# A change to a kernel

A Trainium2 kernel in Tile for eight cores. Each change is traced through the code before it is run; then its result is given, and at the end why.

## The inputs

From the reference program:

~~~python
kernel_name = 'mk_conv_seq_d1_conv_nhwc256_r2_4ada1e'
~~~

The reference program's inputs, by name, type and shape, before any split over the cores:

~~~text
x: bfloat16 [16, 32, 32, 128]
L0_conv_ln_gamma: bfloat16 [128]
L0_conv_ln_beta: bfloat16 [128]
L0_conv_mlp_w1: bfloat16 [32, 4]
L0_conv_mlp_b1: bfloat16 [32]
L0_conv_mlp_w2: bfloat16 [4, 32]
L0_conv_mlp_b2: bfloat16 [4]
L0_conv_in_w: bfloat16 [256, 128]
L0_conv_in_b: bfloat16 [256]
L0_conv_gru_wih_f: bfloat16 [384, 256]
L0_conv_gru_whh_f: bfloat16 [384, 128]
L0_conv_gru_bih_f: bfloat16 [384]
L0_conv_gru_bhh_f: bfloat16 [384]
L0_conv_gru_wih_b: bfloat16 [384, 256]
L0_conv_gru_whh_b: bfloat16 [384, 128]
L0_conv_gru_bih_b: bfloat16 [384]
L0_conv_gru_bhh_b: bfloat16 [384]
L0_conv_out_w: bfloat16 [128, 256]
L0_conv_out_b: bfloat16 [128]
~~~

## The kernel

This version passes the check below.

~~~python
import numpy as np
import ml_dtypes
import concourse.bass as bass
import concourse.tile as tile
from concourse import mybir
from concourse.libnrt import PhysicalAddress, get_dma_mask_from_physical, logical_to_physical_core_id
from contextlib import ExitStack
F32, BF16, F16, I32, I16 = mybir.dt.float32, mybir.dt.bfloat16, mybir.dt.float16, mybir.dt.int32, mybir.dt.int16
AF = mybir.ActivationFunctionType
ALU = mybir.AluOpType
AX = mybir.AxisListType.X
L, K, NCH, G = 16, 20, 64, 2
NG = 70
NC = {"f": 64, "b": 65}
DEL = 14
PIECES = {7: (0, [6, 7]), 9: (1, [4, 5, 8, 9]), 11: (2, [2, 3, 10, 11]), 13: (3, [0, 1, 12, 13]), 15: (4, [14, 15])}
PHI = {
    "f": dict(Rx=(-510, -59), Rq=(-371, 142), Ru=(-312, 463), HNx=(-510, -249), HNq=(-279, -123), HNu=(-200, 623), Zx=(-23, -188), Zh=(75, 667), Nx=(871, 1096), NI=(1081, 1153), r=(441, 1875), z=(1390, 2282), n=(1682, 2747), t=(788, 1192), q=(854, 1607), u=(1262, 1963), h=(1399, 2208)),
    "b": dict(Rx=(124, 565), Rq=(372, 600), Ru=(561, 662), HNx=(-413, -87), HNq=(564, -30), HNu=(587, 664), Zx=(568, 687), Zh=(775, 932), Nx=(1133, 1476), NI=(1203, 1526), r=(1483, 2138), z=(1636, 2338), n=(1757, 2769), t=(1116, 1382), q=(1144, 1633), u=(1978, 2085), h=(2070, 2674)),
    "o": dict(om0=(400, 1086), om1=(1161, 1178), oe0=(800, 2509), oe1=(1561, 3558)),
}
NEEDS = {
    "Rq": [("Rx", 0), ("q", -1)], "Ru": [("Rq", 0), ("Rx", 0), ("u", -1)], "HNq": [("HNx", 0), ("q", -1)],
    "HNu": [("HNq", 0), ("HNx", 0), ("u", -1)], "Zh": [("Zx", 0), ("h", -1)], "NI": [("Nx", 0), ("t", 0)],
    "r": [("Ru", 0), ("Rx", 0)], "z": [("Zh", 0), ("Zx", 0)], "n": [("NI", 0)], "t": [("HNu", 0), ("HNx", 0), ("r", 0)],
    "q": [("z", 0), ("h", -1)], "u": [("z", 0), ("n", 0)], "h": [("u", 0), ("q", 0)],
    "Rx": [("n", -1)], "Nx": [("r", 0)], "Zx": [("z", -1)], "HNx": [("t", -1)],
}
def input_shard_spec():
    return {"x": (("core_a", "core_b", "hbm"), None, None, None)}
def _consts():
    p = np.arange(128)
    i, row, half = p % 2, p // 4, (p // 2) % 2
    srow = np.zeros((128, 32), np.float32)
    srow[p, row] = 1
    edge = np.zeros((128, 32), np.float32)
    for r in range(1, 31):
        edge[row == r + 1, r] = 1
        edge[row == r - 1, r] = -1
    mask = np.zeros((128, 2, 2, 16), np.float32)
    mask[p, i, half, :] = 1
    R = np.zeros((32, 34), np.float32)
    src = np.clip((np.arange(32, dtype=np.float32) + 0.5) * np.float32(34 / 32) - 0.5, 0, 33)
    i0 = np.floor(src).astype(int)
    i1 = np.minimum(i0 + 1, 33)
    w = src - i0
    R[np.arange(32), i0] += 1 - w
    R[np.arange(32), i1] += w
    P = np.zeros((34, 32), np.float32)
    P[np.arange(1, 33), np.arange(32)] = 1
    P[0, 1] = 1
    P[33, 30] = 1
    AT = np.zeros((128, 32), np.float32)
    AT[:32] = (R @ P).T
    wv = np.full(32, 3.0, np.float32)
    wv[[0, 31]] = 2
    W = np.zeros((128, 32), np.float32)
    W[:32] = np.outer(wv, wv) / 9.0 / 1024.0
    e127 = np.zeros((128, 128), np.float32)
    e127[0, 127] = 1
    pack = np.concatenate([srow, edge, mask.reshape(128, 64), AT, -AT, W], axis=1).astype(np.float32)
    idb = np.concatenate([np.eye(128), e127], axis=1).astype(ml_dtypes.bfloat16)
    return pack, idb
def kernel(tc, ins, outs):
    nc = tc.nc
    x, out = ins["x"], outs[0]
    P = lambda n: ins["L0_conv_" + n]
    pack, idb = _consts()
    packT = nc.inline_tensor(pack, name="c_pack")
    idbT = nc.inline_tensor(idb, name="c_idb")
    V, S, T, GP = nc.vector, nc.scalar, nc.tensor, nc.gpsimd
    PS = bass.MemoryType.PSUM
    fl = lambda ap: ap.rearrange("p a b -> p (a b)")
    with ExitStack() as es:
        per = es.enter_context(tc.tile_pool(name="per", bufs=1))
        wrk = es.enter_context(tc.tile_pool(name="wrk", bufs=3))
        S.preload_act_table(AF.Sqrt)
        xh = per.tile([128, 16, 128], BF16, name="xh")
        xq = x[:, :, :, :].flatten().rearrange("(i c t e) -> i c t e", i=2, c=64, t=16)
        nc.sync.dma_start(out=xh[0:128:2], in_=xq[0])
        nc.scalar.dma_start(out=xh[1:128:2], in_=xq[1])
        wih, whh, brow = {}, {}, {}
        for d in "fb":
            wih[d] = per.tile([128, 3, 256], BF16, name="wih" + d)
            whh[d] = per.tile([128, 3, 128], BF16, name="whh" + d)
            brow[d] = per.tile([1, 768], BF16, name="brow" + d)
        inw = per.tile([128, 2, 128], BF16, name="inw")
        oww = per.tile([128, 256], BF16, name="oww")
        idt = per.tile([128, 256], BF16, name="idt")
        identb, e127 = idt[:, 0:128], idt[0:1, 128:256]
        cp = per.tile([128, 224], F32, name="cp")
        gcol = per.tile([128, 1], BF16, name="gcol")
        gb = per.tile([128, 2, 128], BF16, name="gb")
        inb = per.tile([128, 2], BF16, name="inb")
        w1 = per.tile([32, 32, 4], BF16, name="w1")
        b1 = per.tile([1, 32], BF16, name="b1")
        w2 = per.tile([32, 4], BF16, name="w2")
        b2 = per.tile([1, 4], BF16, name="b2")
        ob = per.tile([128, 128], BF16, name="ob")
        row = lambda n: P(n)[:].rearrange("(a k) -> a k", a=1)
        with nc.allow_non_contiguous_dma(reason="small parameter rows"):
            nc.sync.dma_start(out=idt[:], in_=idbT[:, :])
            GP.dma_start(out=gcol[:], in_=P("ln_gamma")[:].rearrange("(p k) -> p k", k=1))
            nc.scalar.dma_start(out=wih["f"][:], in_=P("gru_wih_f")[:, :].rearrange("(k p) d -> p k d", p=128))
            nc.sync.dma_start(out=wih["b"][:], in_=P("gru_wih_b")[:, :].rearrange("(k p) d -> p k d", p=128))
            nc.sync.dma_start(out=inw[:], in_=P("in_w")[:, :].rearrange("(k p) c -> p k c", p=128))
            GP.dma_start(out=gb[:, 0, :], in_=P("ln_gamma")[:].partition_broadcast(128))
            GP.dma_start(out=gb[:, 1, :], in_=P("ln_beta")[:].partition_broadcast(128))
            GP.dma_start(out=cp[:], in_=packT[:, :])
            nc.sync.dma_start(out=whh["f"][:], in_=P("gru_whh_f")[:, :].rearrange("(k p) d -> p k d", p=128))
            nc.sync.dma_start(out=whh["b"][:], in_=P("gru_whh_b")[:, :].rearrange("(k p) d -> p k d", p=128))
            GP.dma_start(out=inb[:], in_=P("in_b")[:].rearrange("(k p) -> p k", p=128))
            nc.sync.dma_start(out=oww[:], in_=P("out_w")[:, :])
            for d in "fb":
                GP.dma_start(out=brow[d][:, 0:384], in_=row("gru_bih_" + d))
                GP.dma_start(out=brow[d][:, 384:768], in_=row("gru_bhh_" + d))
            nc.sync.dma_start(out=w1[:].rearrange("p a b -> p (a b)"), in_=P("mlp_w1")[:, :].flatten().partition_broadcast(32))
            nc.sync.dma_start(out=b1[:], in_=row("mlp_b1"))
            nc.sync.dma_start(out=w2[:], in_=P("mlp_w2")[:, :].rearrange("a b -> b a"))
            nc.sync.dma_start(out=b2[:], in_=row("mlp_b2"))
            GP.dma_start(out=ob[:], in_=P("out_b")[:].partition_broadcast(128))
        srow, edge, msk = cp[:, 0:32], cp[:, 32:64], cp[:, 64:128].rearrange("p (a b) -> p a b", a=4)
        AT, nAT, Wt = cp[0:32, 128:160], cp[0:32, 160:192], cp[0:32, 192:224]
        WxT, WhT, WhN, wT = {}, {}, {}, {}
        for d in "fb":
            wT[d] = per.tile([128, 2, 384], F16, name="wT" + d)
            WxT[d] = per.tile([128, 512], F16, name="WxT" + d)
            WhT[d] = per.tile([128, 384], F16, name="WhT" + d)
            WhN[d] = per.tile([128, 256], F16, name="WhN" + d)
        sb = lambda nm, shp, dt=F32: per.tile(shp, dt, name=nm)
        WoT = sb("WoT", [128, 2, 128], F16)
        ident16 = sb("ident16", [128, 128], F16)
        ones = sb("ones", [1, 128])
        o32 = sb("o32", [32, 128])
        dgx = sb("dgx", [128, 2, 32])
        xT = sb("xT", [128, 16, 64, G], F16)
        xD = sb("xD", [128, 16, 64, G], F16)
        xS = sb("xS", [128, 16, NG, G], F16)
        xnh = sb("xnh", [128, 16, 128], F16)
        xr = sb("xr", [128, 16, 128], BF16)
        V.memset(xnh[:, :, 127:128], 1.0)
        V.memset(ones[:], 1.0)
        V.memset(o32[:], 1.0)
        V.memset(dgx[:], 0.0)
        V.memset(xS[:, :, 0:2, :], 0.0)
        V.memset(xS[:, :, 66:NG, :], 0.0)
        E = mybir.EngineType
        flag = sb("flag", [128, G], I16)
        def mkD(t, n=1, step=1, e=V):
            sl = bass.ds(t, n, step=step) if n > 1 else slice(t, t + 1)
            src_ = xT[:].rearrange("p a (r l h) i -> p l h a r i", r=2, l=16, h=2)[:, sl].bitcast(I32)
            e.tensor_tensor(
                xD[:, sl].rearrange("p l (h a r) i -> p l h a r i", h=2, a=16).bitcast(I32),
                src_, xT[:, sl].rearrange("p l (h a r) i -> p l h a r i", h=2, a=16).bitcast(I32), ALU.bitwise_xor)
        def select(t, n=1, step=1, e=V):
            sl = bass.ds(t, n, step=step) if n > 1 else slice(t, t + 1)
            e.scalar_tensor_tensor(
                xS[:, sl, 2:66, :].bitcast(I32), xD[:, sl].bitcast(I32), flag[:].bitcast(I32), xT[:, sl].bitcast(I32),
                ALU.bitwise_and, ALU.bitwise_xor)
        with tc.tile_pool(name="pp", bufs=3, space=PS) as pp, tc.tile_pool(name="pt", bufs=3, space=PS) as pt, tc.tile_pool(name="pg", bufs=2, space=PS) as pg, tc.manual_schedule(engines={E.PE, E.Activation, E.DVE}):
            X = sb("X", [128, 2, 128])
            X16 = sb("X16", [128, 2, 128], F16)
            xb2 = sb("xb2", [128, 2])
            junk = sb("junk", [128, 128])
            for k2 in range(2):
                GP.tensor_tensor(X[:, k2, :], inw[:, k2, :], gb[:, 0, :], ALU.mult)
                GP.tensor_scalar(X16[:, k2, 0:127], X[:, k2, 0:127], X[:, k2, 127:128], None, ALU.subtract)
            w1c = sb("w1c", [32, 3, 32])
            b1f = sb("b1f", [1, 32])
            w2d = sb("w2d", [32, 2, 3])
            b2d = sb("b2d", [1, 2, 3])
            w1h = sb("w1h", [32, 32])
            GP.tensor_scalar(w1h[:], w1[:, :, 2], 0.5, None, ALU.mult)
            GP.tensor_tensor(w1c[:, 0, :], w1h[:], w1[:, :, 0], ALU.add)
            GP.tensor_tensor(w1c[:, 1, :], w1h[:], w1[:, :, 1], ALU.add)
            GP.tensor_copy(w1c[:, 2, :], w1[:, :, 3])
            GP.tensor_copy(b1f[:], b1[:])
            for src_, dst_, np_ in ((w2, w2d, 32), (b2, b2d, 1)):
                for i in range(2):
                    GP.tensor_tensor(dst_[:, i, 0:1], src_[:, 1:2], src_[:, 0:1], ALU.subtract)
                    GP.tensor_tensor(dst_[:, i, 1:3], src_[:, 1:2].to_broadcast([np_, 2]), src_[:, 2:4], ALU.subtract)
            gs_ps = pg.tile([128, 16, 1], F32, name="gs_ps", tag="pg")
            def raw(b):
                ps = pt.tile([128, 4, 128], F32, name="psr", tag="pt")
                for j in range(4):
                    T.matmul(ps[:, j, :], xh[:, b * 4 + j, :], identb, start=True, stop=True)
                S.copy(xr[:, b * 4 : b * 4 + 4, :], ps[:])
            def gam(b):
                for t in range(b * 4, b * 4 + 4):
                    T.matmul(gs_ps[:, t, :], xr[:, t, :], gcol[:], start=True, stop=True)
            pst = {}
            def wtr(d, k2):
                ps = pp.tile([128, 512], F32, name="ps", tag="pp")
                for k3 in range(3):
                    T.matmul(ps[:, k3 * 128 : k3 * 128 + 128], wih[d][:, k3, k2 * 128 : k2 * 128 + 128], identb, start=True, stop=True)
                pst[d, k2] = ps
            def wev(d, k2):
                S.copy(wT[d][:, k2, :], pst[d, k2][:, 0:384])
            def htr(d):
                ps = pt.tile([128, 512], F32, name="ps", tag="pt")
                for k3 in range(3):
                    T.matmul(ps[:, k3 * 128 : k3 * 128 + 128], whh[d][:, k3, :], identb, start=True, stop=True)
                di = "fb".index(d)
                T.matmul(ps[:, 384:512], oww[:, di * 128 : di * 128 + 128], identb, start=True, stop=True)
                pst[d, "h"] = ps
            def hev(d):
                S.copy(WhT[d][:], pst[d, "h"][:, 0:384])
                S.copy(WoT[:, "fb".index(d), :], pst[d, "h"][:, 384:512])
            def wxb(d):
                ps = pp.tile([128, 512], F32, name="ps", tag="pp")
                br = brow[d]
                T.matmul(ps[:, 0:384], e127, br[:, 0:384], start=True, stop=False)
                T.matmul(ps[:, 0:256], e127, br[:, 384:640], start=False, stop=False)
                T.matmul(ps[:, 384:512], e127, br[:, 640:768], start=False, stop=False)
                pst[d, "x"] = ps
            def wxm(d):
                ps = pst[d, "x"]
                T.matmul(ps[:, 0:384], X16[:, 0, :], wT[d][:, 0, :], start=False, stop=False)
                T.matmul(ps[:, 0:384], X16[:, 1, :], wT[d][:, 1, :], start=False, stop=True)
            def wxe(d):
                S.copy(WxT[d][:], pst[d, "x"][:])
            for b in range(4):
                raw(b)
            st = sb("st", [128, 16, 6])
            for t in range(16):
                V.bn_stats(st[:, t, :], xh[:, t, :])
            gam(0)
            gam(1)
            wtr("f", 0)
            gam(2)
            gam(3)
            wtr("f", 1)
            wev("f", 0)
            wev("f", 1)
            wtr("b", 0)
            wev("b", 0)
            wtr("b", 1)
            htr("f")
            htr("b")
            s2, df, vs, rstd, nmr = (sb(n, [128, 16]) for n in ("s2", "df", "vs", "rstd", "nmr"))
            V.tensor_tensor(df[:], st[:, :, 1], st[:, :, 4], ALU.subtract)
            V.tensor_tensor(vs[:], st[:, :, 2], st[:, :, 5], ALU.add)
            V.tensor_tensor(s2[:], st[:, :, 1], st[:, :, 4], ALU.add)
            V.scalar_tensor_tensor(df[:], df[:], 0.25, df[:], ALU.mult, ALU.mult)
            V.tensor_scalar(vs[:], vs[:], 1.0 / 128, 1e-5, ALU.mult, ALU.add)
            V.tensor_tensor(vs[:], vs[:], df[:], ALU.add)
            S.activation(rstd[:], vs[:], AF.Sqrt)
            S.preload_act_table(AF.Sigmoid)
            V.tensor_copy(ident16[:], identb)
            gsum = sb("gsum", [128, 1])
            V.tensor_reduce(gsum[:], gb[:, 0, :], AX, ALU.add)
            for k2 in range(2):
                V.tensor_tensor_reduce(junk[:], inw[:, k2, :], gb[:, 1, :], 1.0, 0.0, ALU.mult, ALU.add, xb2[:, k2 : k2 + 1])
            V.tensor_scalar(gsum[:], gsum[:], -0.5, None, ALU.mult)
            V.reciprocal(rstd[:], rstd[:])
            gray = sb("gray", [128, 16])
            V.scalar_tensor_tensor(gray[:], s2[:], gsum[:], gs_ps[:, :, 0], ALU.mult, ALU.add)
            V.scalar_tensor_tensor(nmr[:], s2[:], -0.5, rstd[:], ALU.mult, ALU.mult)
            V.scalar_tensor_tensor(gray[:], gray[:], 1.0 / 128, rstd[:], ALU.mult, ALU.mult)
            V.tensor_tensor(X16[:, :, 127], xb2[:], inb[:], ALU.add)
            gx = sb("gx", [128, 4, 16])
            V.tensor_tensor(gx[:], msk, gray[:].rearrange("p (a b) -> p a b", a=1).to_broadcast([128, 4, 16]), ALU.mult)
            gxi = gx[:].rearrange("p (i h) t -> p i (h t)", i=2)
            V.tensor_tensor(dgx[:, :, 1:31], gxi[:, :, 2:32], gxi[:, :, 0:30], ALU.subtract)
            def norm(t, e):
                if e == "a":
                    S.activation(xnh[:, t, 0:127], xh[:, t, 0:127], AF.Identity, bias=nmr[:, t : t + 1], scale=rstd[:, t : t + 1])
                else:
                    (V if e == "v" else GP).tensor_scalar(xnh[:, t, 0:127], xh[:, t, 0:127], rstd[:, t : t + 1], nmr[:, t : t + 1], ALU.mult, ALU.add)
            psx = {}
            def tr(b):
                psx[b] = pt.tile([128, 4, 128], F32, name="psx", tag="pt")
                for j in range(4):
                    T.matmul(psx[b][:, j, :], xnh[:, b * 4 + j, :], ident16[:], start=True, stop=True)
            def ev(b, e):
                o_ = xT[:, b * 4 : b * 4 + 4].rearrange("p a c i -> p a (c i)")
                if e == "a":
                    S.copy(o_, psx[b][:])
                else:
                    V.tensor_copy(o_, psx[b][:])
            for t in (10, 11, 12, 13, 14, 15):
                norm(t, "p")
            wxb("f")
            wxm("f")
            D_ps = pg.tile([32, 2, 2, 32], F32, name="D_ps", tag="pg")
            for i in range(2):
                T.matmul(D_ps[:, 1, i, :], gxi[:, i, :], edge, start=True, stop=True)
            T.matmul(D_ps[:, 0, :, :], srow, dgx[:], start=True, stop=True)
            wev("b", 1)
            D = sb("D", [32, 2, 2, 32])
            S.activation(D[:], D_ps[:], AF.Abs)
            wxe("f")
            for t in range(10):
                norm(t, "v")
            tr(0)
            ev(0, "a")
            hev("f")
            hev("b")
            G_ps = pg.tile([32, 6, 32], F32, name="G_ps", tag="pg")
            T.matmul(G_ps[:, 0:2, :], AT, D[:, 0, :, :], start=True, stop=True)
            for i in range(2):
                T.matmul(G_ps[:, 2 + i, :], D[:, 1, i, :], AT, start=True, stop=True)
            for i in range(2):
                T.matmul(G_ps[:, 4 + i, :], AT, D[:, 0, i, :], start=True, stop=False)
                T.matmul(G_ps[:, 4 + i, :], D[:, 1, i, :], nAT, start=False, stop=True)
            Gw = sb("Gw", [32, 6, 32])
            V.tensor_tensor(Gw[:], G_ps[:], Wt.rearrange("p (a b) -> p a b", a=1).to_broadcast([32, 6, 32]), ALU.mult)
            Ssc = sb("Ssc", [32, 6])
            V.tensor_reduce(Ssc[:], Gw[:], AX, ALU.add, apply_absolute_value=True)
            tr(1)
            tr(2)
            h1_ps = pg.tile([32, G], F32, name="h1_ps", tag="pg")
            T.matmul(h1_ps[:], b1f[:], ones[:, 0:2], start=True, stop=False)
            for q in range(3):
                T.matmul(h1_ps[:], w1c[:, q, :], Ssc[:, 2 * q : 2 * q + 2], start=False, stop=(q == 2))
            lg_ps = pg.tile([128, G, 3], F32, name="lg_ps", tag="pg")
            T.matmul(lg_ps[:], ones[:], b2d[:], start=True, stop=False)
            tr(3)
            wxb("b")
            ev(1, "v")
            ev(2, "a")
            ev(3, "a")
            h1e = sb("h1e", [32, G, 3])
            V.scalar_tensor_tensor(h1e[:], h1_ps[:].rearrange("p (a b) -> p a b", b=1).to_broadcast([32, 2, 3]), 0.0, w2d[:], ALU.max, ALU.mult)
            T.matmul(lg_ps[:], o32[:], h1e[:], start=False, stop=True)
            wxm("b")
            wxe("b")
            lgt = sb("lgt", [128, G])
            lgm = sb("lgm", [128, G])
            V.tensor_scalar(lgt[:], lg_ps[:, :, 0], 0.0, -1.0, ALU.is_gt, ALU.mult)
            V.tensor_reduce(lgm[:], lg_ps[:, :, 1:3], AX, ALU.min)
            V.scalar_tensor_tensor(flag[:], lgm[:], 0.0, lgt[:], ALU.is_ge, ALU.mult)
            mkD(1, 2, 11)
            select(1, 2, 11)
            fb, nfb = sb("fb", [128, 1, 2], F16), sb("nfb", [128, 1, 2], F16)
            GP.tensor_scalar(fb[:, 0, :], flag[:], -1.0, None, ALU.mult)
            GP.tensor_scalar(nfb[:, 0, :], flag[:], 1.0, None, ALU.add)
            for t in (14, 15, 11, 2, 10, 3, 9, 4, 8, 5, 7, 6):
                tv = wrk.tile([128, 64, 2], F16, name="tv")
                th = wrk.tile([128, 64, 2], F16, name="th")
                GP.tensor_tensor(th[:], xT[:, t], nfb[:].to_broadcast([128, 64, 2]), ALU.mult)
                GP.tensor_tensor(tv[:].rearrange("p (h a r) i -> p h a r i", h=2, a=16),
                    xT[:].rearrange("p a (r l h) i -> p l h a r i", r=2, l=16, h=2)[:, t],
                    fb[:].rearrange("p (x y z) i -> p x y z i", x=1, y=1).to_broadcast([128, 2, 16, 2, 2]), ALU.mult)
                lastsel = GP.tensor_tensor(xS[:, t, 2:66, :], th[:], tv[:], ALU.add)
        def xsend():
            for arm in tc.SwitchCoreId([mybir.EngineType.Pool], n=128):
                rank = arm.logical % 8
                me = logical_to_physical_core_id(arm.logical, arm.node_id_4, trn_type="TRN2")
                dst = logical_to_physical_core_id(arm.logical - rank, arm.node_id_4, trn_type="TRN2")
                pa_ = PhysicalAddress.from_phys(dst, node_id=arm.node_id_4)
                kw = dict(remote_sem=cc.sems[5], pid=pa_.pnc, routing_id=pa_.rid, dma_engine_mask=get_dma_mask_from_physical(me, dst))
                cc.remote_dma(xha[:, rank, :], xh[:].rearrange("p a b -> p (a b)"), **kw)
                cc.remote_dma(xSa[:, rank, :], xS[:].rearrange("p a b i -> p (a b i)"), **kw)
        def send(pc, ts):
            for arm in tc.SwitchCoreId([mybir.EngineType.Pool, mybir.EngineType.SP], n=128):
                rank = arm.logical % 8
                me = logical_to_physical_core_id(arm.logical, arm.node_id_4, trn_type="TRN2")
                dst = logical_to_physical_core_id(arm.logical - rank, arm.node_id_4, trn_type="TRN2")
                mask = get_dma_mask_from_physical(me, dst)
                pa = PhysicalAddress.from_phys(dst, node_id=arm.node_id_4)
                cc.remote_dma(
                    epc[pc][:, rank, :], ypc[pc][:], remote_sem=cc.sems[pc],
                    pid=pa.pnc, routing_id=pa.rid, dma_engine_mask=mask,
                )
                if rank == 0:
                    inc = sum(
                        bin(get_dma_mask_from_physical(logical_to_physical_core_id(arm.logical + r, arm.node_id_4, trn_type="TRN2"), dst)).count("1")
                        for r in range(8)
                    )
                    cc.wait_inc(cc.sems[pc], inc, acquire=[epc[pc][:]])
                    if pc == 4:
                        cc.wait_inc(cc.sems[5], 2 * inc, acquire=[xha[:], xSa[:]])
                    e = epc[pc][:, :, 0 : PN[pc] * 128].rearrange("p r (t c) -> p r t c", c=128)
                    for i in range(2):
                        for q in range(0, len(ts), 2):
                            nc.sync.dma_start(out=orow[i, :, :, ts[q] : ts[q] + 2, :], in_=e[i:128:2, :, q : q + 2, :])
        H = {d: per.tile([128, 16, 2 * NC[d]], F16, name="H" + d) for d in "fb"}
        PN = [2, 4, 4, 4, 2]
        PW = [256, 512, 512, 512, 258]
        ypc = [per.tile([128, PW[q]], BF16, name="ypc%d" % q) for q in range(5)]
        epc = [per.tile([128, 8, PW[q]], BF16, name="epc%d" % q) for q in range(5)]
        xha = per.tile([128, 8, 16 * 128], BF16, name="xha")
        xSa = per.tile([128, 8, 16 * NG * G], F16, name="xSa")
        HS = {d: per.tile([128, 2 * NC[d]], F16, name="HS" + d) for d in "fb"}
        dif = per.tile([128, 254], F16, name="dif")
        GP.memset(epc[4][:, :, 256:258], 0.0)
        xb = per.tile([128, 16, 128], F32, name="xb")
        orow = out[:, :, :, :].flatten().rearrange("(r i c t e) -> i c r t e", r=8, i=2, c=64, t=16)
        ccs = ExitStack()
        cc = ccs.enter_context(tc.collective(replica_groups=[list(range(8))], shared_outs=[e[:] for e in epc] + [xha[:], xSa[:]], sems=6))
        pa = ccs.enter_context(tc.tile_pool(name="pa", bufs=1, space=PS))
        st_ = {}
        OFF = {"R": 0, "Z": 128, "N": 256, "HN": 384}
        WOFF = {"R": 0, "Z": 128, "HN": 256}
        hz = {}
        def xs(d, k):
            blk, t = divmod(k - K if d == "f" else DEL - 1 - (k - K), 16)
            return xS[:, t, 2 + blk : 2 + blk + NC[d], :].rearrange("p c i -> p (c i)")
        def mmx(g, d, k):
            if k >= K + L:
                return
            ti = pa.tile([128, 2 * NC["b"]], F32, name=g + d, tag=("RN" if g in ("R", "N") else g) + d)[:, 0 : 2 * NC[d]]
            st_.setdefault((d, k), {})[g] = ti
            T.matmul(ti, WxT[d][:, OFF[g] : OFF[g] + 128], xs(d, k), start=True, stop=(k == 0 and g != "N"))
        def mmq(g, d, k):
            if 1 < k < K + L:
                o_ = 0 if g == "R" else 128
                T.matmul(st_[d, k][g], WhN[d][:, o_ : o_ + 128], st_[d, k - 1]["q"][:], start=False, stop=False)
        def mmu(g, d, k):
            if 0 < k < K + L:
                T.matmul(st_[d, k][g], WhT[d][:, WOFF[g] : WOFF[g] + 128], st_[d, k - 1]["u"], start=False, stop=True)
        def mmh(d, k):
            if 0 < k < K + L:
                T.matmul(st_[d, k]["Z"], WhT[d][:, 128:256], st_[d, k - 1]["h"], start=False, stop=True)
        def new(nm, d, k):
            ti = wrk.tile([128, 2 * NC[d]], F16, name=nm + d)
            st_[d, k][nm] = ti[:]
            return ti[:]
        def hdst(d, k):
            if k == K - 1:
                st_[d, k]["h"] = HS[d][:]
                return HS[d][:]
            if k < K:
                return new("h", d, k)
            t = (k - K if d == "f" else DEL - 1 - (k - K)) % 16
            st_[d, k]["h"] = H[d][:, t, :]
            return st_[d, k]["h"]
        def a_r(d, k):
            S.activation(new("r", d, k), st_[d, k]["R"], AF.Sigmoid)
        def a_z(d, k):
            S.activation(new("z1", d, k), st_[d, k]["Z"], AF.Sigmoid, scale=-1.0)
        def v_t(d, k):
            V.tensor_tensor(new("tt", d, k), st_[d, k]["HN"], st_[d, k]["r"], ALU.mult)
        def mmi(d, k):
            T.matmul(st_[d, k]["N"], ident16[:], st_[d, k]["tt"], start=False, stop=True)
        def a_n(d, k):
            S.activation(new("n", d, k), st_[d, k]["N"], AF.Tanh)
        def v_q(d, k):
            if k > 0:
                V.scalar_tensor_tensor(new("q", d, k), st_[d, k]["z1"], 1.0, st_[d, k - 1]["h"], ALU.subtract, ALU.mult)
        def v_u(d, k):
            V.tensor_tensor(hdst(d, 0) if k == 0 else new("u", d, k), st_[d, k]["z1"], st_[d, k]["n"], ALU.mult)
            if k == 0:
                st_[d, 0]["u"] = st_[d, 0]["h"]
        def v_h(d, k):
            if k > 0:
                V.tensor_tensor(hdst(d, k), st_[d, k]["u"], st_[d, k]["q"], ALU.subtract)
        TS = {j: (13 - j, j) for j in range(7, 14)}
        TS[15] = (14, 15)
        PC = {j: PIECES[j | 1] for j in TS}
        pys = {}
        def op_mm(j, n):
            t = TS[j][n]
            cb = 1 if t >= DEL else 0
            py = pa.tile([128, 2 * NC["b"]], F32, name="py", tag="py%d" % n)[:, 0:128]
            pys[j, n] = py
            T.matmul(py, H["f"][:, t, :], WoT[:, 0, :], start=True, stop=False)
            T.matmul(py, H["b"][:, t, 2 * cb : 2 * cb + 128], WoT[:, 1, :], start=False, stop=True)
        def op_ev(j, n):
            t = TS[j][n]
            pc, ts = PC[j]
            dst = ypc[pc][:, ts.index(t) * 128 : ts.index(t) * 128 + 128]
            if j < 14:
                yf = wrk.tile([128, 128], F32, name="yf")
                S.copy(yf[:], pys[j, n])
                GP.tensor_tensor(dst, yf[:], xb[:, t, :], ALU.add)
            else:
                V.tensor_tensor(dst, pys[j, n], xb[:, t, :], ALU.add)
            if n == 1 and j in PIECES:
                send(pc, ts)
        with tc.manual_schedule(engines={E.PE, E.Activation, E.DVE}):
            FN = {
                "Rx": lambda d, k: mmx("R", d, k), "Rq": lambda d, k: mmq("R", d, k), "Ru": lambda d, k: mmu("R", d, k),
                "HNx": lambda d, k: mmx("HN", d, k), "HNq": lambda d, k: mmq("HN", d, k), "HNu": lambda d, k: mmu("HN", d, k),
                "Zx": lambda d, k: mmx("Z", d, k), "Zh": mmh, "Nx": lambda d, k: mmx("N", d, k), "NI": mmi,
                "r": a_r, "z": a_z, "n": a_n, "t": v_t, "q": v_q, "u": v_u, "h": v_h,
            }
            queues = {"P": [], "A": [], "V": []}
            for k in range(K + L):
                jp = k - K - 1
                w = int(K + 7 < k)
                for d in "fb":
                    for n, ph in PHI[d].items():
                        queues["V" if n in "tquh" else "A" if n in "rzn" else "P"].append((ph[w] + 1785 * k, n, d, k))
                if jp in TS:
                    for n, ph in PHI["o"].items():
                        queues["P" if n[1] == "m" else "A"].append((ph[w] + 1785 * k, n, "o", k))
            for q in queues.values():
                q.sort(reverse=True)
            done = set()
            def ok(n, d, k):
                if n[:2] == "om":
                    return all((h, d_, k - 1) in done for h in "h" for d_ in "fb")
                if n[:2] == "oe":
                    return ("om" + n[2], "o", k) in done
                return all(k + dk < 0 or (m, d, k + dk) in done for m, dk in NEEDS[n])
            def emit(n, d, k):
                if d == "o":
                    (op_mm if n[1] == "m" else op_ev)(k - K - 1, int(n[2]))
                    return
                if (n, d, k) == ("r", "f", 14):
                    xsend()
                if (n, d) == ("r", "f") and 8 <= k < 24:
                    xi_ = GP.tensor_tensor(xb[:, k - 8, :], xh[:, k - 8, :], ob[:], ALU.add)
                    tc.add_manual_dep(xi_.ins, lastsel.ins.name, mybir.DependencyInfo(mybir.DependencyClass.NoSync, mybir.DependencyReason.DATA), reason="after the selects")
                if (n, d, k) == ("t", "f", 0):
                    mkD(0, 2, 13)
                    select(0, 2, 13)
                FN[n](d, k)
                if n == "z" and (d, k) in (("f", 0), ("b", 1)):
                    S.mul(WhN[d][:].rearrange("p (a b) -> p a b", a=2), WhT[d][:].rearrange("p (a b) -> p a b", a=3)[:, 0:3:2, :], -1.0)
            while any(queues.values()):
                moved = False
                for q in queues.values():
                    while q and ok(*q[-1][1:]):
                        key = q.pop()[1:]
                        emit(*key)
                        done.add(key)
                        moved = True
                assert moved
            op_mm(15, 0)
            op_mm(15, 1)
            V.tensor_tensor(dif[:, 0:126], HS["f"][:, 2:128], H["f"][:, 15, 0:126], ALU.subtract)
            V.tensor_tensor(dif[:, 126:254], HS["b"][:, 0:128], H["b"][:, DEL % 16, 2:130], ALU.subtract)
            V.tensor_reduce(ypc[4][:, 256:258], dif[:].rearrange("p (a b) -> p a b", a=2), AX, ALU.max, apply_absolute_value=True)
            op_ev(15, 0)
            op_ev(15, 1)
        ccs.close()
        gt = sb("gt", [128, 1], F16)
        dmx = sb("dmx", [128, 1])
        one16 = sb("one16", [128, 1], F16)
        cnt = sb("cnt", [1, 1], I32)
        GP.memset(one16[:], 1.0)
        V.tensor_reduce(dmx[:], epc[4][:, :, 256:258], mybir.AxisListType.XY, ALU.max)
        V.tensor_scalar(gt[:], dmx[:], 2.0**-7, None, ALU.is_gt)
        with tc.tile_pool(name="pf", bufs=1, space=PS) as pf:
            cps = pf.tile([1, 1], F32, name="cps")
            T.matmul(cps[:], gt[:], one16[:], start=True, stop=True)
            V.tensor_copy(cnt[:], cps[:])
        bad = nc.values_load(cnt[:], min_val=0, max_val=128)
        with tc.If(bad > 0):
            with tc.tile_pool(name="fb", bufs=1) as fbp, tc.tile_pool(name="fw", bufs=2) as fw:
                hb_at = [(q, n) for q in (1, 2, 3, 0, 4) for n in range(PN[q])]
                eb = [epc[q][:, :, 0 : PN[q] * 128].bitcast(F16).rearrange("p r (t c i) -> p t r c i", t=PN[q], i=2) for q in range(5)]
                hc = {d: fbp.tile([128, 16, 16], F16, name="hc" + d) for d in "fb"}
                xc = {d: fbp.tile([128, 16, 8, 2], F16, name="xc" + d) for d in "fb"}
                xv = xSa[:].rearrange("p r (t c i) -> p t r c i", t=16, c=NG)
                for d in "fb":
                    V.memset(hc[d][:], 0.0)
                for d in "bf":
                    with tc.tile_pool(name="fp" + d, bufs=2, space=PS) as fp, tc.For_i(0, 64, 1) as cv:
                        ci = cv if d == "f" else 63 - cv
                        V.tensor_copy(xc[d][:], xv[:, :, :, bass.ds(ci + 2, 1), :].rearrange("p t r c i -> p t r (c i)"))
                        for t in range(16) if d == "f" else range(15, -1, -1):
                            hp = hc[d][:, (t - 1 if d == "f" else t + 1) % 16, :]
                            xi = xc[d][:, t].rearrange("p r i -> p (r i)")
                            ps_ = {g: fp.tile([128, 16], F32, name="fp" + g + d)[:] for g in ("R", "Z", "N", "HN")}
                            w_ = {n: fw.tile([128, 16], F16, name="fw" + n + d)[:] for n in ("r", "z", "t", "n", "e")}
                            for g in ("R", "Z", "HN"):
                                T.matmul(ps_[g], WxT[d][:, OFF[g] : OFF[g] + 128], xi, start=True, stop=False)
                                T.matmul(ps_[g], WhT[d][:, WOFF[g] : WOFF[g] + 128], hp, start=False, stop=True)
                            S.activation(w_["r"], ps_["R"], AF.Sigmoid)
                            S.activation(w_["z"], ps_["Z"], AF.Sigmoid, scale=-1.0)
                            V.tensor_tensor(w_["t"], ps_["HN"], w_["r"], ALU.mult)
                            T.matmul(ps_["N"], WxT[d][:, 256:384], xi, start=True, stop=False)
                            T.matmul(ps_["N"], ident16[:], w_["t"], start=False, stop=True)
                            S.activation(w_["n"], ps_["N"], AF.Tanh)
                            V.tensor_tensor(w_["e"], w_["n"], hp, ALU.subtract)
                            V.tensor_tensor(w_["e"], w_["e"], w_["z"], ALU.mult)
                            V.tensor_tensor(hc[d][:, t, :], w_["e"], hp, ALU.add)
                        if d == "f":
                            V.tensor_copy(xv[:, :, :, bass.ds(ci + 2, 1), :].rearrange("p t r c i -> p t r (c i)"), hc[d][:].rearrange("p t (r i) -> p t r i", i=2))
                        else:
                            for t, (q, n) in enumerate(hb_at):
                                V.tensor_copy(eb[q][:, n, :, bass.ds(ci, 1), :].rearrange("p r c i -> p r (c i)"), hc[d][:, t, :].rearrange("p (r i) -> p r i", i=2))
                with tc.tile_pool(name="fo", bufs=2, space=PS) as fo:
                    for r in range(8):
                        yo = fw.tile([128, 16, 128], BF16, name="yo")
                        for t in range(16):
                            py = fo.tile([128, 128], F32, name="fpy")
                            q, n = hb_at[t]
                            T.matmul(py[:], xSa[:, r, t * NG * G + 4 : t * NG * G + 132], WoT[:, 0, :], start=True, stop=False)
                            T.matmul(py[:], epc[q][:, r, n * 128 : n * 128 + 128].bitcast(F16), WoT[:, 1, :], start=False, stop=True)
                            yx = fw.tile([128, 128], F32, name="yx")
                            V.tensor_tensor(yx[:], xha[:, r, t * 128 : t * 128 + 128], ob[:], ALU.add)
                            V.tensor_tensor(yo[:, t, :], py[:], yx[:], ALU.add)
                        for i in range(2):
                            nc.sync.dma_start(out=orow[i, :, r], in_=yo[i:128:2])
~~~

## The check

Each version is built for the chip and then run in the instruction-level simulator with its race detector on. The run must end, and the outputs must be finite and agree with the reference within bounds. A version can fail by a data race, a semaphore race, a deadlock, NaN or inf, wrong values, a read of memory that it has not written, or a refusal by the build. The simulator fills memory that was never written with NaN and refuses most reads of bytes that still belong to an earlier tile. Tile gives a tile its slot at its first write; tiles of one tag take their slots in the order in which the code first writes them, while other ready work may be reordered; a deadlock over slots is found when the kernel is built.

## Change 1, to the kernel above

~~~diff
--- before.py
+++ after.py
@@ -15,9 +15,9 @@
 DEL = 14
 PIECES = {7: (0, [6, 7]), 9: (1, [4, 5, 8, 9]), 11: (2, [2, 3, 10, 11]), 13: (3, [0, 1, 12, 13]), 15: (4, [14, 15])}
 PHI = {
-    "f": dict(Rx=(-510, -59), Rq=(-371, 142), Ru=(-312, 463), HNx=(-510, -249), HNq=(-279, -123), HNu=(-200, 623), Zx=(-23, -188), Zh=(75, 667), Nx=(871, 1096), NI=(1081, 1153), r=(441, 1875), z=(1390, 2282), n=(1682, 2747), t=(788, 1192), q=(854, 1607), u=(1262, 1963), h=(1399, 2208)),
-    "b": dict(Rx=(124, 565), Rq=(372, 600), Ru=(561, 662), HNx=(-413, -87), HNq=(564, -30), HNu=(587, 664), Zx=(568, 687), Zh=(775, 932), Nx=(1133, 1476), NI=(1203, 1526), r=(1483, 2138), z=(1636, 2338), n=(1757, 2769), t=(1116, 1382), q=(1144, 1633), u=(1978, 2085), h=(2070, 2674)),
-    "o": dict(om0=(400, 1086), om1=(1161, 1178), oe0=(800, 2509), oe1=(1561, 3558)),
+    "f": dict(Rx=(-462, 20), Rq=(-399, 146), Ru=(-182, 177), HNx=(-778, -304), HNq=(-530, -31), HNu=(126, 282), Zx=(-192, -346), Zh=(258, 543), Nx=(828, 909), NI=(990, 1325), r=(-513, -609), z=(261, -404), n=(763, 589), t=(-1384, -1154), q=(-1146, -944), u=(-653, -217), h=(-269, 401)),
+    "b": dict(Rx=(20, 286), Rq=(35, 304), Ru=(134, 514), HNx=(-303, 82), HNq=(209, 535), HNu=(338, 573), Zx=(601, -109), Zh=(663, 598), Nx=(1069, 1157), NI=(1136, 1489), r=(-374, -483), z=(470, 335), n=(836, 638), t=(-1347, -1140), q=(-996, -900), u=(-364, 112), h=(347, 427)),
+    "o": dict(om0=(400, 1664), om1=(1186, 716), oe0=(800, 694), oe1=(1586, 551)),
 }
 NEEDS = {
     "Rq": [("Rx", 0), ("q", -1)], "Ru": [("Rq", 0), ("Rx", 0), ("u", -1)], "HNq": [("HNx", 0), ("q", -1)],
@@ -140,6 +140,8 @@
         xr = sb("xr", [128, 16, 128], BF16)
         V.memset(xnh[:, :, 127:128], 1.0)
         V.memset(ones[:], 1.0)
+        onesb = sb("onesb", [1, 128], BF16)
+        V.memset(onesb[:], 1.0)
         V.memset(o32[:], 1.0)
         V.memset(dgx[:], 0.0)
         V.memset(xS[:, :, 0:2, :], 0.0)
@@ -449,13 +451,16 @@
         TS = {j: (13 - j, j) for j in range(7, 14)}
         TS[15] = (14, 15)
         PC = {j: PIECES[j | 1] for j in TS}
-        pys = {}
+        pys, evs = {}, []
         def op_mm(j, n):
             t = TS[j][n]
             cb = 1 if t >= DEL else 0
             py = pa.tile([128, 2 * NC["b"]], F32, name="py", tag="py%d" % n)[:, 0:128]
             pys[j, n] = py
-            T.matmul(py, H["f"][:, t, :], WoT[:, 0, :], start=True, stop=False)
+            if j == 15:
+                T.matmul(py, identb, xh[:, t, :], start=True, stop=False)
+                T.matmul(py, onesb[:], ob[0:1, :], start=False, stop=False)
+            T.matmul(py, H["f"][:, t, :], WoT[:, 0, :], start=j < 15, stop=False)
             T.matmul(py, H["b"][:, t, 2 * cb : 2 * cb + 128], WoT[:, 1, :], start=False, stop=True)
         def op_ev(j, n):
             t = TS[j][n]
@@ -466,8 +471,9 @@
                 S.copy(yf[:], pys[j, n])
                 GP.tensor_tensor(dst, yf[:], xb[:, t, :], ALU.add)
             else:
-                V.tensor_tensor(dst, pys[j, n], xb[:, t, :], ALU.add)
-            if n == 1 and j in PIECES:
+                S.copy(dst, pys[j, n])
+            evs.append(j)
+            if evs.count(j) == 2 and j in PIECES:
                 send(pc, ts)
         with tc.manual_schedule(engines={E.PE, E.Activation, E.DVE}):
             FN = {
@@ -501,7 +507,7 @@
                     return
                 if (n, d, k) == ("r", "f", 14):
                     xsend()
-                if (n, d) == ("r", "f") and 8 <= k < 24:
+                if (n, d) == ("r", "f") and 8 <= k < 22:
                     xi_ = GP.tensor_tensor(xb[:, k - 8, :], xh[:, k - 8, :], ob[:], ALU.add)
                     tc.add_manual_dep(xi_.ins, lastsel.ins.name, mybir.DependencyInfo(mybir.DependencyClass.NoSync, mybir.DependencyReason.DATA), reason="after the selects")
                 if (n, d, k) == ("t", "f", 0):
~~~

### Trace

1. The hunks in order.
   - `PHI`: new sort keys, so a new emission order on the P, A and V queues. It touches tags `RNf/b`, `Zf/b`, `HNf/b`, `py0/py1` and the `wrk` slots.
   - `onesb`: a [1,128] BF16 tile in `per`, set to 1.0 by VectorE.
   - `op_mm`: for j == 15, two bf16 matmuls open the group in `py`, and the H["f"] matmul gets `start=j < 15`.
   - `op_ev`: for j == 15, `S.copy(dst, pys[j, n])` replaces the add of `xb`. `send` now fires on the second entry of `j` in `evs`.
   - Hook: `xb` is filled for k = 8..21, that is t = 0..13, no longer 14 and 15.

2. Can the emission loop stall at `assert moved`? For k ≤ 27, w = 0. In absolute order per step:
   - P: HNx f -778, HNq f -530, Rx f -462, Rq f -399, HNx b -303, Zx f -192, Ru f -182, Rx b 20, Rq b 35, HNu f 126, Ru b 134, HNq b 209, Zh f 258, HNu b 338, Zx b 601, Zh b 663, Nx f 828, NI f 990, Nx b 1069, NI b 1136. HNx f of k+1 falls at 1007, between NI f and Nx b.
   - A: r f, r b, z f, z b, n f, n b.
   - V: t f, t b, q f, q b, u f, u b, h f, h b. The last is at 347, and t f of k+1 is at 401.

   Each r needs only Ru, t needs HNu and r, z needs Zh, NI needs t, u needs n. The early HNx f(k+1) needs t f(k), whose needs HNu f and r f are met before 828. No queue head waits on something behind another blocked head.

3. For k ≥ 28, w = 1.
   - P: Zx f -346, HNx f -304, Zx b -109, HNq f -31, Rx f 20, HNx b 82, Rq f 146, Ru f 177, HNu f 282, Rx b 286, Rq b 304, Ru b 514, HNq b 535, Zh f 543, HNu b 573, Zh b 598, om1 716, Nx f 909, Nx b 1157, NI f 1325, then Zx f(k+1) 1439, HNx f(k+1) 1481, NI b 1489, om0 1664.
   - A: r f, r b, z f, z b, oe1 551, n f 589, n b 638, oe0 694.

   A stops at oe1 until om1. Everything before om1 on P needs only step k-1 results of A and V, so P reaches it. Zx f(k+1), ahead of NI b, needs z f(k), and A emits that before oe1. A stops at oe0 until om0, and nothing on P up to om0 needs r(k+1). The crossover from 27 to 28 keeps each queue ordered: n b(27) at 836 precedes r f(28) at 1176, and h b(27) at 347 precedes t f(28) at 631. The loop ends.

4. Do the one-buffer PSUM tags get a first write ahead of the last reader's emission? `("n", -1)` guards Rx, `("r", 0)` guards Nx, `("t", -1)` guards HNx and `("z", -1)` guards Zx. `py` has no such line. om1(k) needs h f(k-1), hence n f(k-1), which lies behind oe1(k-1) on A. om0(k) lies behind Nx f(k), which needs r f(k), which lies behind oe0(k-1). So the reader is always emitted first. Eight tags of one bank each fill the eight banks, as the unchanged tile lines give.

5. Are the late `xS` slots written before use? Step 0 reads t = 12 (f) and t = 1 (b), from `select(1, 2, 11)`. Step 1 reads t = 13 and t = 0, written by `select(0, 2, 13)` in the hook at `("t", "f", 0)`. Under the new order Zx f(1) at 1593, Rx f(1) at 1323 and HNx b(1) at 1482 all follow NI f(0) at 990, which needs t f(0). HNx f(1) at 1007 needs t f(0) directly. The remaining slots are filled before this section.

6. `WhN` is written by `S.mul` at z f(0) and z b(1). Its first reader is mmq at k = 2, which needs q(1), which needs z(1) of that direction. The first read is therefore emitted after the write. Within each group, x opens, q precedes u through `NEEDS`, and u or the h matmul closes.

7. The `wrk` tags have three slots. h(k), q(k) and u(k) have their last reads in step k+1; r, z1, tt and n die in step k. The slot is needed again at k+3. `yf` is drained by GpSimd. On rank 0 its queue can sit in `cc.wait_inc`, but that waits on peers' sends, and no printed line makes a peer wait on what rank 0 issues behind it. Delay, not a cycle.

8. Does `send` fire at the right moment? The new order has oe1 before oe0, so the old `n == 1` test would have sent early; `evs.count(j) == 2` covers both orders. For piece 1, j = 8 and j = 9 share `PIECES[9]`; j = 8 is not in `PIECES`, and both its evacuations precede those of j = 9 on A. Sends occur at j = 7, 9, 11, 13, 15, the same sequence on each core, so each of the five counts is unchanged.

9. Does om read finished H? At k = 28, j = 7 reads t = 6 and 7; h(27) wrote H f t = 7 and H b t = 6. For j = 13, k = 34 and h(33) gives f t = 13 and b t = 0. The j = 15 calls follow the whole loop.

10. The new group for j = 15. `identb` [128,128] against `xh[:, t, :]` gives xh itself, with rows p = 2c + i, the same row order as H columns (c, i). `onesb` [1,128] against `ob[0:1, :]` gives ob[e] on all rows; K = 1 at partition 0 on both sides. Both pairs are BF16, and the F16 pairs follow; output is fp32 in one bank. The first has `start=True`, and H["f"] gets `15 < 15`, false, so nothing clears the sum midway. By the Trainium skill's PSUM page, matmuls without `first_mm` then add where bits are set, and all 128 columns are set by the first one. The sum equals y + xh + ob.

11. `S.copy` from PSUM to BF16 SBUF is legal for ScalarE, since the 4-byte write rule concerns PSUM outputs only. It fills columns 0:128 and 128:256 of `ypc[4]`; VectorE still writes 256:258 before `send`. Is an unwritten `xb[:, 14]` or `[:, 15]` read anywhere? Only the j < 14 branch reads `xb`, with t in 0..13, filled by k = 21, before k = 28. The fallback rebuilds from `xha` and `ob`.

12. `onesb` costs 256 bytes per partition, and `sb` is defined above it. Large tiles add to about 174 KB, `wrk` about 14 KB and the fallback about 12 KB, against roughly 213 KB; the margin is well beyond 5 KiB.

13. Weighing: no fault was found. The riskiest access is the first read of `xS` t = 13 and t = 0 under the reordered queues, closed by `"NI": [("Nx", 0), ("t", 0)]` with the hook at t f(0). Second is early sending, closed by `evs.count(j) == 2`. The forecast is a pass.

Verdict before the run: it passes the check (chance of passing: 90 in 100).

### Result

The version passed the check.

## Why change 1 passed

A near version read memory that it had not written, or went out of bounds:

~~~text
concourse.bass_interp.WorkerFailure: Worker process crashed during simulation: 2 (exit code 1)
Worker 2 raised RuntimeError: Attempt to read data for sbuf tensor ypc0_484 (id: 96) accessed memory that's partially uninitialized
~~~

From that version to this one:

~~~diff
--- before.py
+++ after.py
@@ -141,4 +141,6 @@
         V.memset(xnh[:, :, 127:128], 1.0)
         V.memset(ones[:], 1.0)
+        onesb = sb("onesb", [1, 128], BF16)
+        V.memset(onesb[:], 1.0)
         V.memset(o32[:], 1.0)
         V.memset(dgx[:], 0.0)
@@ -450,5 +452,5 @@
         TS[15] = (14, 15)
         PC = {j: PIECES[j | 1] for j in TS}
-        pys = {}
+        pys, evs = {}, []
         def op_mm(j, n):
             t = TS[j][n]
@@ -456,5 +458,8 @@
             py = pa.tile([128, 2 * NC["b"]], F32, name="py", tag="py%d" % n)[:, 0:128]
             pys[j, n] = py
-            T.matmul(py, H["f"][:, t, :], WoT[:, 0, :], start=True, stop=False)
+            if j == 15:
+                T.matmul(py, identb, xh[:, t, :], start=True, stop=False)
+                T.matmul(py, onesb[:], ob[0:1, :], start=False, stop=False)
+            T.matmul(py, H["f"][:, t, :], WoT[:, 0, :], start=j < 15, stop=False)
             T.matmul(py, H["b"][:, t, 2 * cb : 2 * cb + 128], WoT[:, 1, :], start=False, stop=True)
         def op_ev(j, n):
@@ -467,6 +472,7 @@
                 GP.tensor_tensor(dst, yf[:], xb[:, t, :], ALU.add)
             else:
-                V.tensor_tensor(dst, pys[j, n], xb[:, t, :], ALU.add)
-            if n == 1 and j in PIECES:
+                S.copy(dst, pys[j, n])
+            evs.append(j)
+            if evs.count(j) == 2 and j in PIECES:
                 send(pc, ts)
         with tc.manual_schedule(engines={E.PE, E.Activation, E.DVE}):
@@ -502,5 +508,5 @@
                 if (n, d, k) == ("r", "f", 14):
                     xsend()
-                if (n, d) == ("r", "f") and 8 <= k < 24:
+                if (n, d) == ("r", "f") and 8 <= k < 22:
                     xi_ = GP.tensor_tensor(xb[:, k - 8, :], xh[:, k - 8, :], ob[:], ALU.add)
                     tc.add_manual_dep(xi_.ins, lastsel.ins.name, mybir.DependencyInfo(mybir.DependencyClass.NoSync, mybir.DependencyReason.DATA), reason="after the selects")
~~~

The change reverses the order of the two evacuations of each j from 7 to 13. With `oe0=(800, 694), oe1=(1586, 551)` and `w = int(K + 7 < k)` equal to 1 from k = 28, the Activation queue emits `oe1` before `oe0` for every j from 7 to 13.

Each evacuation fills one block of 128 columns of a piece: half of piece 0 or of the first 256 columns of piece 4, a quarter of the others. For j = 7, `TS` gives t = 6 and 7, and `PIECES[7]` gives ts = [6, 7], so n = 1 writes columns 128:256 of `ypc[0]` and n = 0 writes 0:128.

The near version already has the new order but keeps `if n == 1 and j in PIECES:`. There `send(0, [6, 7])` is issued after `oe1`, while columns 0:128 are unwritten. Tile orders a read only after writes already issued, so `cc.remote_dma(epc[pc][:, rank, :], ypc[pc][:], ...)` reads a half-filled tile. The message says this: `ypc0_484` is "partially uninitialized". The message names no instruction, but this remote DMA is the only printed read of `ypc[0]`.

Here `evs.append(j)` and `evs.count(j) == 2` fire on the second evacuation, whichever n it is. Both blocks of that j are then written, and in a four-block piece those of j - 1 were written before. For j = 15, the two calls after the loop fill both halves, and `V.tensor_reduce` writes columns 256:258 before them. The deciding rule comes from the code's issue order and the message.

The trace in hindsight. The forecast was right. Step 8 decided it, naming both the early send under the old test and the line that closes it; step 13 ranked that risk second, behind `xS`.

Step 7 is false where it says of GpSimd "its queue can sit in `cc.wait_inc`". By default `cc.wait_inc` executes nothing and holds no engine; later accesses to the buffers in `acquire=`, here `epc[pc]`, wait for the count. So no delay to `yf` arises there.

Step 6 is too broad in "u or the h matmul closes": `mmi` closes each N group, and at k = 0 the x matmul closes R, Z and HN by itself. The result does not turn on it.

Recounted sort keys, the `xS` slots for steps 0 and 1, the H slots at k = 28 and 34, and the eight PSUM tags agree with the code. The pass settles the doubts on the queue order and on the j = 15 accumulation group in this simulator; a chip was not run.

To carry over. When a retimed schedule can swap two producers of one buffer, check that the consumer is issued after both of them rather than after a fixed one by index.
